# A change to a kernel

A Trainium2 kernel in raw Bass. Each change is traced through the code before it is run; then its result is given, and at the end why.

## The inputs

The reference program's inputs, by name, type and shape:

~~~text
L0_attn_a_x: float32 [4, 1024, 128]
L0_attn_a_Wk: float32 [128, 128]
L0_attn_a_Wq: float32 [128, 128]
L0_attn_a_Wv: float32 [128, 128]
L0_attn_a_Wo: float32 [128, 128]
L0_attn_a_bo: float32 [128]
L0_attn_a_kln_w: float32 [8]
L0_attn_a_kln_b: float32 [8]
L0_attn_a_qln_w: float32 [8]
L0_attn_a_qln_b: float32 [8]
L0_attn_b_ternary_factor_u: float32 [1024, 128]
L0_attn_b_ternary_factor_v: float32 [1024, 128]
L0_ffn_ln1_g: float32 [128]
L0_ffn_ln1_b: float32 [128]
L0_ffn_attn_w: float32 [128, 128]
L0_ffn_ln2_g: float32 [128]
L0_ffn_ln2_b: float32 [128]
L0_ffn_gate_w: float32 [8, 128]
L0_ffn_gate_proj: float32 [8, 512, 128]
L0_ffn_up_proj: float32 [8, 512, 128]
L0_ffn_down_proj: float32 [8, 128, 512]
~~~

## The kernel

This version passes the check below. Parts that the changes do not touch are left out, as marked.

~~~python
from contextlib import ExitStack
import concourse.bass as bass
from concourse import mybir
F32 = mybir.dt.float32
F32R = mybir.dt.float32r
BF16 = mybir.dt.bfloat16
U32 = mybir.dt.uint32
I32 = mybir.dt.int32
ALU = mybir.AluOpType
ACT = mybir.ActivationFunctionType
AX = mybir.AxisListType
P = 128
BATCH, SEQ, DIM = 4, 1024, 128
TILES = SEQ // P
ALL = BATCH * TILES
HALF = 512
EPS = 1e-5
HEADS, HD = 16, 8
GROUP = 4
GROUPS = HEADS // GROUP
# ... lines 21 to 27 left out
GTOK = 4
# ... lines 29 to 49 left out
    def __init__(self, eng, sem, base=0):
        self.eng, self.sem, self.base, self.n = eng, sem, base, 0
# ... lines 52 to 55 left out
def row_moments(dve, link, stats, mean, spread, work, tiles, spread_twice=None):
    even, odd = stats[:, 0:tiles, 1], stats[:, 0:tiles, 4]
    link(dve.tensor_tensor(mean, even, odd, ALU.add))
    link(dve.tensor_tensor(work, even, odd, ALU.subtract))
    link(dve.scalar_tensor_tensor(out=work, in0=work, scalar=0.25, in1=work, op0=ALU.mult, op1=ALU.mult))
    link(dve.tensor_tensor(spread, stats[:, 0:tiles, 2], stats[:, 0:tiles, 5], ALU.add))
    link(dve.scalar_tensor_tensor(out=spread, in0=spread, scalar=1.0 / DIM, in1=work, op0=ALU.mult, op1=ALU.add))
    link(dve.tensor_scalar(mean, mean, 0.5, None, ALU.mult))
    if spread_twice is not None:
        link(dve.tensor_scalar(spread_twice, spread, 1.0 + EPS, EPS * EPS, ALU.mult, ALU.add))
    return dve.tensor_scalar(spread, spread, EPS, None, ALU.add)
# ... lines 67 to 98 left out
def setup_phase(nc, d, k):
    with ExitStack() as ctx, ExitStack() as phase:
# ... lines 101 to 103 left out
        def sem(name):
            sems.append(ctx.enter_context(nc.semaphore(name)))
            return sems[-1]
# ... lines 107 to 150 left out
        def _(act):
            act.wait_ge(first_spread, 1)
            act.activation(k["a_dev"][:, :], k["a_spread"][:, :], ACT.Sqrt).then_inc(first_dev, 1)
# ... lines 154 to 202 left out
        def _(dve):
# ... lines 204 to 210 left out
            row_moments(dve, link, k["a_stats"], k["a_mean"][:, :], k["a_spread"][:, :], k["a_work"][:, :], TILES).then_inc(first_spread, 1)
# ... lines 212 to 214 left out
                dve.tensor_scalar(k["a_z"][:, t, :], k["x"][:, t * DIM:(t + 1) * DIM], k["a_mean"][:, t:t + 1], k["a_rstd"][:, t:t + 1],
                                  ALU.subtract, ALU.mult)
# ... lines 217 to 222 left out
            dve.tensor_reduce(head_sums[:, :], by_head, AX.X, ALU.add).then_inc(centre, 1)
# ... lines 224 to 261 left out
def attention_phase(nc, d, k):
    RINGS = 6
    HALVES_OF = 2
    HALF_T = TILES // HALVES_OF
# ... lines 266 to 268 left out
    UNITS_BATCH = GROUPS * (SCORE_UNITS + MAX_UNITS + 4 + 2 + 2) + 2 + TILES + 2 + 2
    EARLY = ALL // HALVES
# ... lines 271 to 277 left out
    with ExitStack() as ctx, ExitStack() as phase:
        def sb(name, shape, dt=F32):
            return ctx.enter_context(nc.sbuf_tensor(name, shape, dt))
        sems = []
# ... lines 282 to 288 stand in the diff
        spare = sb("a_spare", [P, SQUARES + SCALES])
        qk_sq = spare[:, 0:SQUARES].rearrange("p (a t h s) -> p a t h s", a=2, t=TILES, h=HEADS)
        prob = [sb(f"a_prob{i}", [P, GROUP, SEQ]) for i in range(2)]
        qk_var = sb("a_qk_var", [P, 2, TILES, HEADS])
        qk_rstd = spare[:, SQUARES:].rearrange("p (a t h) -> p a t h", a=2, t=TILES)
        qk_dev = qk_var
        v_next = sb("a_v_next", [P, TILES, HEADS, HD])
        v1, q_st, k_st = k["v1"], k["q_st"], k["k_st"]
        qT, kT, qmT = ([sb(f"a_{n}{i}", [P, SEQ], F32R) for i in range(c)] for n, c in (("qT", 2), ("kT", 1), ("qmT", 2)))
        maxima, first_max = sb("a_maxima", [P, TILES, GROUP]), sb("a_first_max", [P, HALF_T, GROUP])
        masked_out = [sb(f"a_masked_out{i}", [P, HALF]) for i in range(MASKED_OUTS)]
        oT = sb("a_oT", [P, SEQ])
        o_den = sb("a_o_den", [P, TILES, GROUP])
        o_tok = sb("a_o_tok", [P, TILES, HEADS, HD])
        o_tokT = sb("a_o_tokT", [P, SEQ])
        proj = k["a_proj"]
        steps = sb("a_steps", [P, TILES])
# ... lines 306 to 311 stand in the diff
        def after_rows(start, width):
            return spare[:, EARLY * ROW + start:EARLY * ROW + start + width]
# ... lines 314 to 331 left out
        x_in, rows_clear, link_sem, var_ready, dev_ready, z_ready, stack_ready, shift_ready = (
            sem(n) for n in ("a_x_in", "a_rows_clear", "a_link", "a_var_ready", "a_dev_ready", "a_z_ready", "a_stack_ready", "a_shift_ready"))
        squares_ready, rstd_ready, scaled_done, affine_done, v_ready = (
# ... lines 335 to 340 stand in the diff
        second_var, second_dev, second_scaled, chosen_ready, places_ready = (
            sem(n) for n in ("a_second_var", "a_second_dev", "a_second_scaled", "a_chosen_ready", "a_places_ready"))
        queries_rounded, queries_ready = sem("a_queries_rounded"), sem("a_queries_ready")
        unit_full, kept, weighed, o_free = (sem(n) for n in ("a_unit_full", "a_kept", "a_weighed", "a_o_free"))
# ... lines 345 to 351 left out
        SCORES = [(pieces, h) for pieces in SCORE_PIECES for h in range(GROUP)]
        MAXES = [(pieces, (h + GROUP // 2) % GROUP) for pieces in MAX_PIECES for h in range(GROUP)]
# ... lines 354 to 358 left out
        MAXES_LOW = 12
        PROB_AT = {(0, 0): (0, 0), (0, 1): (0, 0), (1, 0): (1, 0), (1, 1): (1, 0), (2, 0): (0, 2 * P), (2, 1): (0, 0), (3, 0): (0, P),
# ... lines 361 to 366 stand in the diff
        HEAD_AT = {(0, 12): 0, (0, 20): 1, (0, 28): 2, (1, 4): 3, (1, 13): 4, (1, 22): 5}
        ONCE_AT = {(0, 0): ("half_moments", 0), (0, 5): ("half_dev", 0), (0, 8): ("half_scales", 0), (1, 33): ("second_moments", 0),
# ... lines 369 to 372 left out
        def early_steps(stage, i):
            if (stage, i) in ONCE_AT:
                yield ONCE_AT[stage, i]
            if stage == 0 and i in (10, 14, 18, 22):
                yield "plain_rows", (10, 14, 18, 22).index(i)
            for what, after in (("head_product", 8), ("head_turn", 4), ("head_rows", 0)):
                if (stage, i - after) in HEAD_AT:
                    yield what, HEAD_AT[stage, i - after]
            if stage == 1 and i in (31, 33, 35, 37):
                yield "add_rows", (i - 31) // 2
            if stage == 2 and 10 <= i < 10 + EARLY and i % 2 == 0:
                yield "keep_rows", i // 2 - 5
            if (stage, i) in SENT_AT[0:EARLY_SENDS]:
                yield "send", SENT_AT.index((stage, i))
        def sequence(g, prev, prep, follows, stage=None):
            two_ahead, first = prep or g < HALVES_OF, follows and not prev
            begin, end, made = 6 if first else 0, 37, 0
            for i in range(SCORE_UNITS):
                yield "score", i
                if prev and follows and i == 0:
                    yield "spread_high", 0
                if g == 1 and i == 0:
                    yield "stack_keys", 3
                    yield "stack_queries", 3
                if first and i in (1, 3):
                    for n in range(HALVES_OF):
                        yield ("next_keys", "next_queries")[i // 2], n
                if prev and i == 3:
                    yield "turn_high", 0
                if prev and i == 5:
                    for n in WEIGHED_LATE:
                        yield "weigh", n
                if prev and i == 9:
                    yield "empty_out", 0
                if two_ahead and i in (24, 31, 33, 35):
                    yield ("keys", "queries")[i // 33], (24, 31, 33, 35).index(i) % HALVES_OF
                if two_ahead and i == LOW_KEYS_DONE + 1:
                    yield "spread_low", 0
                if follows and begin <= i <= end:
                    upto = -(-MAX_UNITS * (i - begin + 1) // (end - begin + 1))
                    for n in range(made, upto):
                        yield "max", n
                        if n == MAXES_LOW - 1:
                            yield "shift", 0
                    made = upto
                    if i == end:
                        yield "shift", 1
                for n in WEIGHED_AFTER.get(i, ()):
                    yield "weigh", n
                if prev and i == 17:
                    for n in range(HALVES_OF):
                        yield "turn_out", n
# ... lines 425 to 441 stand in the diff
                if prev and g == 0 and 32 <= i <= 36:
                    yield ("add_x", 0) if i == 32 else ("out_stats", i - 33)
                if follows and i == 21:
                    yield "turn_low", 0
                if stage is not None:
                    yield from early_steps(stage, i)
        def stage_of(b, g):
            G = GROUPS * b + g - (GROUPS * BATCH - HEAD_STAGES)
            return G if G >= 0 else None
        def opening():
            for n in range(MAX_UNITS):
                yield "max", n
                if n == MAXES_LOW - 1:
                    yield "shift", 0
            yield "turn_low", 0
            yield "shift", 1
# ... lines 458 to 481 left out
        def _(sp):
            for nb in range(1, BATCH):
                sp.dma_start(k["x"][:, nb * TILES * DIM:(nb + 1) * TILES * DIM].rearrange("p (n e) -> p n e", e=DIM),
                             d["x"][nb].rearrange("(n p) e -> p n e", p=P)).then_inc(x_in, 16)
# ... lines 486 to 490 left out
            def spread(G, half):
# ... lines 492 to 539 left out
        def _(pe):
# ... lines 541 to 551 left out
            def turn_z(u, nb, tiles):
                if nb:
                    pe.wait_ge(z_ready, nb)
                return turn_tiles(u, lambda t: z[:, t, :], tiles)
            def project(u, t, z_made=()):
# ... lines 557 to 559 left out
            def turn_keys(u, nb, g, n):
                pe.wait_ge(stack_ready, GROUPS * nb + g + 1)
                return turn_tiles(u, heads_of(k_st, g), tiles_of(n))
            def turn_queries(u, nb, g, n):
                pe.wait_ge(queries_ready, GROUPS * nb + g + 1)
                return turn_tiles(u, heads_of(q_st, g), tiles_of(n))
            def maxima_unit(u, G, n, stacks=()):
# ... lines 567 to 569 left out
                if n in KEYS_FROM:
                    pe.wait_ge(k_spread[KEYS_FROM.index(n)], 16 * GROUP * (G + 1))
# ... lines 572 to 586 left out
            def weigh(u, b, g, j, made):
                G = GROUPS * b + g
# ... lines 589 to 635 left out
            def group(u, b, g, prev, prep, follows, shifted, stacks, high=None):
                G = GROUPS * b + g
# ... lines 638 to 681 left out
            z_made = {tiles[0]: turn_z(u, 0, tiles) for tiles in OPENING_TILES}
            for t in range(TILES):
                project(u, t, (z_made[t],) if t in z_made else ())
# ... lines 685 to 702 left out
            for g in (1, 2, 3):
                shifted, stacks = group(u, b, g, True, False, g < GROUPS - 1, shifted, stacks)
            for n in WEIGHED_LATE:
                weigh(u, b, GROUPS - 1, n, u.n)
            normed = [turn_out(u, GROUPS * BATCH - 1, n) for n in range(HALVES_OF)]
            turned = [turn_tokens(u, n, normed[n]) for n in range(HALVES_OF)]
            for n in range(HALVES_OF):
# ... lines 710 to 723 stand in the diff
                u.wait_full(act)
                act.copy(zT[:, tiles[0] * P:(tiles[-1] + 1) * P], src[:, 0:len(tiles) * P]).then_inc(u.free(), 1)
            def projected(u, t):
                src = u.next()
                u.wait_full(act)
                act.copy(qk[:, t, :, :, :].rearrange("p a h s -> p (a h s)"), src[:, 0:2 * DIM])
                act.copy(v_next[:, t, :, :].rearrange("p h s -> p (h s)"), src[:, 2 * DIM:3 * DIM]).then_inc(u.free(), 1)
                return u.n
            def values(u, made):
                for n in made:
                    u.wait_emptied(act, n)
# ... lines 735 to 749 left out
            def head_rows(i):
                act.wait_ge(half_scaled, 1)
                twice = half_columns(0)[2].start
                for j, t in enumerate(range(*STEPS[i])):
                    ins = act.activation(head_norm[:, j * DIM:(j + 1) * DIM], k["x"][:, t * DIM:(t + 1) * DIM], ACT.Identity,
                                         bias=k["x_away"][:, t:t + 1], scale=k["x_rstd"][:, twice + t:twice + t + 1])
# ... lines 756 to 767 left out
            def group(u, b, g, prev, prep, follows, projects=()):
                G, ahead = GROUPS * b + g, (g + 1) % GROUPS
                for what, n in sequence(g, prev, prep, follows, stage_of(b, g)):
# ... lines 771 to 774 left out
                    elif what == "empty_out":
                        empty_out(G - 1)
                        if g == 0:
                            values(u, projects)
                    elif what == "turn_tokens":
                        empty(u, half_of(o_tokT, n))
                    elif what == "turn_z":
                        empty_z(u, range(n * HALF_T, (n + 1) * HALF_T))
                    elif what == "project":
                        projects = (*projects, projected(u, n))
                    elif what == "keys":
                        empty(u, half_of(kT[0], n))
                    elif what == "queries":
                        empty(u, half_of(qT[g % 2], n))
                    elif what == "turn_high":
                        empty(u, half_of(qmT[g % 2], 1))
# ... lines 791 to 797 stand in the diff
                        act.wait_ge(half_var, 1)
                        half_deviations(act, k, 0).then_inc(half_dev, 1)
                    elif what == "head_rows":
# ... lines 801 to 805 left out
                    elif what == "second_dev":
                        act.wait_ge(second_var, 1)
                        act.activation(rstd2, spread2, ACT.Sqrt).then_inc(second_dev, 1)
                    elif what == "keep_rows":
                        keep_rows(n)
                return projects
            u = Units(0, 0)
            for tiles in OPENING_TILES:
                empty_z(u, tiles)
            made = [projected(u, t) for t in range(TILES)]
            first_head_dev()
            act.wait_ge(cleared, 1)
            values(u, made[-RINGS:])
            for i in range(4):
                empty(u, half_of((kT, qT)[i // HALVES_OF][0], i % HALVES_OF))
            head_dev(0, slice(GROUP, HEADS))
# ... lines 822 to 832 left out
            for g in (1, 2, 3):
                group(u, b, g, True, False, g < GROUPS - 1)
            empty_out(GROUPS * BATCH - 1)
# ... lines 836 to 839 left out
        def _(pool):
            def square(nb, a, heads=slice(0, HEADS)):
                one = qk[:, :, a, heads, :]
                pool.tensor_tensor(qk_sq[:, a, :, heads, :], one, one, ALU.mult).then_inc(squares_ready, 1)
# ... lines 844 to 850 stand in the diff
                    pool.wait_ge(scaled_done, 4 * nb + 2 * (1 - a) + i + 1)
                    pool.tensor_tensor(one, one, w, (ALU.mult, ALU.add)[i]).then_inc((scaled_done, affine_done)[i], 1)
            def stack_keys(nb, g):
                heads = slice(g * GROUP, (g + 1) * GROUP)
                key, ks = qk[:, :, 1, heads, :], k_st[:, :, heads, :]
                pool.wait_ge(affine_done, 2 * nb + 1)
                pool.tensor_copy(ks[:, :, :, 0:HD].bitcast(F32R), key).then_inc(rounded, 1)
                pool.wait_ge(rounded, GROUPS * nb + g)
                pool.tensor_tensor(ks[:, :, :, 2 * HD:3 * HD].bitcast(F32R), key, ks[:, :, :, 0:HD], ALU.subtract)
                pool.tensor_copy(ks[:, :, :, HD:2 * HD], ks[:, :, :, 0:HD]).then_inc(stack_ready, 1)
            def stack_queries(nb, g):
                heads = slice(g * GROUP, (g + 1) * GROUP)
                query, qs = qk[:, :, 0, heads, :], q_st[:, :, heads, :]
                pool.wait_ge(affine_done, 2 * nb + 2)
                pool.memset(qs[:, :, :, 3 * HD:3 * HD + 2], 0.0)
                pool.tensor_copy(qs[:, :, :, 0:HD].bitcast(F32R), query).then_inc(queries_rounded, 1)
                pool.wait_ge(queries_rounded, GROUPS * nb + g)
                pool.tensor_tensor(qs[:, :, :, HD:2 * HD].bitcast(F32R), query, qs[:, :, :, 0:HD], ALU.subtract)
                pool.tensor_copy(qs[:, :, :, 2 * HD:3 * HD], qs[:, :, :, 0:HD]).then_inc(queries_ready, 1)
            def keep(u, G, j, made):
                u.wait_emptied(pool, made)
                pool.tensor_tensor(steps[:, j:j + 1], ones_column, ones_column, ALU.add)
                at, off = prob_of(j, j * P)
                mine = at[:, :, j * P - off:(j + 1) * P - off]
                pool.affine_select(out=mine, in_=mine, compare_op=ALU.is_ge, fill=0.0, base=0, pattern=[[0, GROUP], [1, P]],
# ... lines 876 to 880 left out
            def plain_rows(g):
# ... lines 882 to 884 left out
                pool.tensor_tensor(own, xs, over_row(k["x_mean"][:, mine]), ALU.subtract).then_inc(plain_part, 1)
                pool.wait_ge(plain_part, g + 1)
                pool.tensor_tensor(own, own, over_row(k["x_rstd"][:, mine]), ALU.mult).then_inc(plain_done, 1)
# ... lines 888 to 900 left out
            def group(u, b, g, prev, prep, follows, projects=()):
                G = GROUPS * b + g
                for what, n in sequence(g, prev, prep, follows, stage_of(b, g)):
# ... lines 904 to 910 left out
                    elif what == "project":
                        u.next()
                        projects = (*projects, u.n)
# ... lines 914 to 930 left out
                return projects
# ... lines 932 to 935 left out
            for a in (1, 0):
                square(0, a, slice(GROUP, HEADS))
            for a in (1, 0):
                affine(0, a, slice(GROUP, HEADS))
            pool.wait_ge(cleared, 2)
            for g in (1, 2):
                stack_keys(0, g)
                stack_queries(0, g)
# ... lines 944 to 952 left out
            for g in (1, 2, 3):
                group(u, b, g, True, False, g < GROUPS - 1)
            pool.wait_ge(k["sent", "f1"][0], 16 * EARLY_SENDS)
        @block.vector
        def _(dve):
# ... lines 958 to 986 stand in the diff
                for made in range(3 + TILES - RINGS, 3 + TILES):
                    u.wait_emptied(dve, made)
                for a in range(2):
                    one = qk[:, :, a, heads, :]
                    ins = dve.tensor_tensor(qk_sq[:, a, :, heads, :], one, one, ALU.mult)
                link(ins)
                for a in range(2):
                    ins = dve.tensor_reduce(qk_var[:, a, :, heads], qk_sq[:, a, :, heads, :], AX.X, ALU.add)
                link(ins)
                var = qk_var[:, :, :, heads]
                dve.tensor_scalar(var, var, 1.0 / HD, EPS, ALU.mult, ALU.add).then_inc(first_var, 1)
                dve.wait_ge(first_dev, 1)
                link(dve.reciprocal(qk_rstd[:, :, :, heads], qk_dev[:, :, :, heads]))
                for a in range(2):
                    one = qk[:, :, a, heads, :]
                    ins = dve.tensor_tensor(one, one, qk_rstd[:, a, :, heads].unsqueeze(3).broadcast_to(rows), ALU.mult)
                link(ins)
                for i in range(2):
                    for a in range(2):
                        one = qk[:, :, a, heads, :]
# ... lines 1007 to 1009 left out
            def stack_first(link):
                heads = slice(0, GROUP)
                key, query = qk[:, :, 1, heads, :], qk[:, :, 0, heads, :]
                ks, qs = k_st[:, :, heads, :], q_st[:, :, heads, :]
# ... lines 1014 to 1019 left out
                dve.memset(qs[:, :, :, 3 * HD:3 * HD + 2], 0.0).then_inc(queries_ready, 1)
# ... lines 1021 to 1041 left out
            def shift(u, link, g, n, made):
                u.wait_emptied(dve, made)
                mine, heads = slice(n * HALF_T, (n + 1) * HALF_T), slice(g * GROUP, (g + 1) * GROUP)
# ... lines 1045 to 1048 left out
                dve.scalar_tensor_tensor(out=lo.bitcast(F32R), in0=maxima[:, mine, :], scalar=-1.0, in1=hi,
                                         op0=ALU.mult, op1=ALU.subtract).then_inc(shift_ready, 1)
            def normalise(u, link, g, n):
# ... lines 1052 to 1056 left out
                dve.tensor_tensor(o_tok[:, mine, g * GROUP:(g + 1) * GROUP, :], o[:, :, :, 0:HD],
                                  o_den[:, mine, :].unsqueeze(3).broadcast_to([P, HALF_T, GROUP, HD]), ALU.mult).then_inc(u.free(), 1)
# ... lines 1059 to 1105 left out
            def second_moments(u, link, made):
# ... lines 1107 to 1109 left out
                row_moments(dve, link, k["stats"][:, 0:EARLY, :], mean2, spread2, k["x_work"][:, :], EARLY).then_inc(second_var, 1)
                _, plain, twice = half_columns(0)
                link(dve.tensor_tensor(slope, k["x_rstd"][:, plain], k["x_dev"][:, twice], ALU.mult))
# ... lines 1113 to 1183 left out
            def early_table(link):
# ... lines 1185 to 1187 left out
                link(dve.tensor_reduce(expert_sum, at_block, AX.X, ALU.add))
                dve.tensor_scalar(k["early_code"][:, :], expert_sum, -1.0, float(EXPERTS + 1), ALU.mult, ALU.add)
                dve.tensor_scalar(k["early_expert"][:, :], expert_sum[0:1, :], -1.0, None, ALU.add)
            def group(u, link, b, g, prev, prep, follows, masked_by, head_made=()):
                ahead, projected = (g + 1) % GROUPS, []
                for what, n in sequence(g, prev, prep, follows, stage_of(b, g)):
                    if what == "max":
                        made = maxima_unit(u, n, masked_by)
                    elif what == "next_keys":
                        dve.wait_ge(k_spread[n], 16 * GROUP)
# ... lines 1198 to 1202 left out
                    elif what == "turn_out":
                        normalise(u, link, (g - 1) % GROUPS, n)
                    elif what == "project_out":
                        projected.append(add_out(u, link, b - 1, n))
                    elif what == "add_x":
                        add_x(u, link, b - 1, projected)
                    elif what == "out_stats":
                        out_stats(b - 1, n)
# ... lines 1211 to 1223 stand in the diff
                        dve.wait_ge(half_dev, 1)
                        half_scales(dve, link, k, 0).then_inc(half_scaled, 1)
                    elif what == "head_turn":
# ... lines 1227 to 1250 left out
            dve.memset(v1[:, :, :, HD:HD + 1], 1.0).then_inc(cleared, 1)
            dve.memset(q_st[:, :, :, :], 0.0).then_inc(cleared, 1)
            dve.wait_ge(cleared, 2)
# ... lines 1254 to 1261 stand in the diff
                if what == "max":
                    made = maxima_unit(u, n, masked_by)
                elif what == "shift":
# ... lines 1265 to 1279 left out
            made = tuple(n - UNITS_BATCH for n in made)
            for g in (1, 2, 3):
                made = group(u, link, b, g, True, False, g < GROUPS - 1, masked_by, made)
            for n in range(HALVES_OF):
                normalise(u, link, GROUPS - 1, n)
# ... lines 1285 to 1288 left out
def moe_phase(nc, d, k, name, first_time, out_dram=None):
# ... lines 1290 to 1296 left out
    HALF_TILES = ALL // HALVES
# ... lines 1298 to 1304 left out
    with ExitStack() as ctx, ExitStack() as phase:
# ... lines 1306 to 1308 left out
        def sem(n):
            sems.append(ctx.enter_context(nc.semaphore(f"{name}_{n}")))
            return sems[-1]
# ... lines 1312 to 1360 left out
        link_sem, stats_done, var_ready, dev_ready, scale_ready = (
            sem(n) for n in ("link", "stats_done", "var_ready", "dev_ready", "scale_ready"))
# ... lines 1363 to 1404 left out
        def landing(a, g):
            side, at = (h, g) if not a else (flat_rows[g // 2], g % 2)
            return side[:, at * TOP * COLS:(at + 1) * TOP * COLS]
        @block.sync
        def _(sp):
# ... lines 1410 to 1431 left out
            def bring_back(a):
# ... lines 1433 to 1436 left out
                for g in range(HALF_GROUPS):
                    at = a * HALF_TILES + g * GTOK
                    sp.dma_start(landing(a, g).rearrange("p (t n e) -> p t n e", n=TOP, e=DIM),
                                 rows[:, at:at + GTOK, :, :]).then_inc(landed[a * HALF_GROUPS + g], 16)
# ... lines 1441 to 1477 left out
        def _(pe):
# ... lines 1479 to 1488 left out
            def head(a):
# ... lines 1490 to 1499 left out
                for i, g in enumerate(mine):
# ... lines 1501 to 1504 left out
                    for j in range(PAIRS):
                        if q:
                            pe.wait_ge(product_free, PAIRS * (q - 1) + j + 1)
                        for t in range(2):
                            at = (2 * j + t) * P
# ... lines 1510 to 1520 left out
            if first_time:
# ... lines 1522 to 1524 left out
                for i in range(FACTOR_PARTS):
# ... lines 1526 to 1529 left out
                    for j in range(HALF // DIM):
                        at = i * HALF + j * DIM
# ... lines 1532 to 1599 left out
        def _(act):
            def normalise(g):
# ... lines 1602 to 1605 left out
                for t in range(GTOK):
                    at = g * GTOK + t
# ... lines 1608 to 1610 left out
            def keep_rows(a):
                act.wait_ge(second_scaled, a)
                for g in groups(a):
                    for t in range(GTOK):
                        at, mine = g * GTOK + t, g * GTOK + t - a * HALF_TILES
# ... lines 1616 to 1625 left out
            def head(a):
# ... lines 1627 to 1642 left out
                act.wait_ge(var_ready, 2 * a)
                act.activation(dev2[:, :], spread2[:, :], ACT.Sqrt).then_inc(dev_ready, 1)
# ... lines 1645 to 1650 left out
            act.wait_ge(var_ready, 1)
            half_deviations(act, k, 1).then_inc(dev_ready, 1)
# ... lines 1653 to 1682 left out
            if first_time:
                act.wait_ge(var_ready, 3)
                act.activation(k["x_dev"][:, tiles(0)], k["x_dev"][:, tiles(0)], ACT.Sqrt).then_inc(dev_ready, 1)
        @block.gpsimd
        def _(pool):
            def plain_rows(g):
# ... lines 1689 to 1692 left out
                pool.tensor_tensor(own, xs, means, ALU.subtract).then_inc(centred, 1)
# ... lines 1694 to 1729 left out
        def _(dve):
# ... lines 1731 to 1741 left out
            def weight_low(c):
                e, mat, cols = chunk(c)
                dve.wait_ge(weight_hi, c + 1)
                dve.tensor_tensor(w_lo[mat][:, cols], out[c % 2][:, :], w_hi[mat][:, cols].bitcast(F32), ALU.subtract).then_inc(weight_free, 1)
            def head(a):
# ... lines 1747 to 1763 left out
                row_moments(dve, link, k["stats"][:, tiles(a), :], mean2[:, :], spread2[:, :], work2[:, :], HALF_TILES).then_inc(var_ready, 1)
                values, (_, plain, twice) = logits[:, tiles(a), :], half_columns(a)
                link(dve.tensor_tensor(slope[:, :], k["x_rstd"][:, plain], k["x_dev"][:, twice], ALU.mult))
# ... lines 1767 to 1769 left out
                dve.wait_ge(dev_ready, 2 * a)
# ... lines 1771 to 1780 left out
            def late_moments():
                dve.wait_ge(last_stats, 1)
                half_moments(dve, link, k, 1).then_inc(var_ready, 1)
            def late_scales():
                dve.wait_ge(dev_ready, 1)
# ... lines 1786 to 1897 left out
            dve.tensor_tensor(second[:, :], second[:, :], best[:, :], ALU.subtract).then_inc(gap_ready, 1)
            def rows_in(b):
# ... lines 1900 to 1909 left out
                dve.tensor_tensor(t_lo[turn][:, :], t32[turn][:, :], t_hi[turn][:, :].bitcast(F32), ALU.subtract).then_inc(t_lo_ready, 1)
# ... lines 1911 to 1923 left out
            def token_stats(t):
                dve.wait_ge(token_done, t + 1)
                stats_of(k["x"], t)
# ... lines 1927 to 1968 left out
            if first_time:
                dve.wait_ge(token_done, HALF_TILES)
                link(stats_of(k["x"], HALF_TILES - 1))
                row_moments(dve, link, k["stats"][:, tiles(0), :], k["x_mean"][:, tiles(0)], k["x_dev"][:, tiles(0)], k["x_work"][:, :],
                            HALF_TILES).then_inc(var_ready, 1)
                dve.wait_ge(dev_ready, 3)
                dve.reciprocal(k["x_rstd"][:, tiles(0)], k["x_dev"][:, tiles(0)])
# ... lines 1976 to 1983 left out
def message_phase(nc, k):
# ... lines 1985 to 1991 left out
    LATE = ALL // HALVES
# ... lines 1993 to 2001 left out
    with ExitStack() as ctx, ExitStack() as phase:
# ... lines 2003 to 2005 left out
        def sem(n):
            sems.append(ctx.enter_context(nc.semaphore(f"m_{n}")))
            return sems[-1]
        def ps(n, width):
            return ctx.enter_context(nc.psum_tensor(f"m_{n}", [P, width], F32))
        mean, spread, work, dev, rstd = (sb(n, [P, ALL]) for n in ("mean", "spread", "work", "dev", "rstd"))
# ... lines 2012 to 2051 left out
        link_sem, var_ready, dev_ready, z_ready, z_full, zT_high, zT_ready = (
            sem(n) for n in ("link", "var_ready", "dev_ready", "z_ready", "z_full", "zT_high", "zT_ready"))
# ... lines 2054 to 2100 left out
        def first(n):
# ... lines 2102 to 2104 left out
        def at(c, number):
# ... lines 2106 to 2115 left out
        def _(sp):
# ... lines 2117 to 2133 left out
            def bring_back(g):
                rows = k["back_rows"][0:DUMP, :].rearrange("(t p n) e -> p t n e", p=P, n=TOP)
                at = LATE + g * GTOK
                sp.dma_start(landing[g % 2][:, :, :, :], rows[:, at:at + GTOK, :, :]).then_inc(landed[g % 2], 16)
# ... lines 2138 to 2159 left out
        def _(pe):
            def turn_z(b):
                for i in range(2):
                    if b:
                        pe.wait_ge(msg_added, 2 * (b * CH - 3) + i + 1)
                    pe.wait_ge(z_ready, 2 * b + i + 1)
# ... lines 2166 to 2353 left out
        def _(act):
            def deviation(i):
                mine = slice(i * LATE, (i + 1) * LATE)
                act.wait_ge(var_ready, i)
                act.activation(dev[:, mine], spread[:, mine], ACT.Sqrt).then_inc(dev_ready, 1)
# ... lines 2359 to 2435 left out
            def body(b, c, n, p):
# ... lines 2437 to 2450 left out
                if routed_at(b, c, SECOND_AT + 1):
                    act.wait_ge(second_var, 1)
                    act.activation(rstd2[:, :], spread2[:, :], ACT.Sqrt).then_inc(second_dev, 1)
# ... lines 2454 to 2477 left out
        def _(pool):
            def low_factors(m, p):
                pool.wait_ge(uv_taken, 2 * m + 2)
                pool.tensor_tensor(own_lo[p][:, :], uv32[:, :], own_hi[p][:, :].bitcast(F32), ALU.subtract).then_inc(lo_ready, 1)
# ... lines 2482 to 2498 left out
            def plain_rows(g):
# ... lines 2500 to 2502 left out
                pool.tensor_tensor(own, xs, over_row(k["x_mean"][:, mine]), ALU.subtract).then_inc(plain_part, 1)
                pool.wait_ge(plain_part, g + 1)
                pool.tensor_tensor(own, own, over_row(k["x_rstd"][:, mine]), ALU.mult).then_inc(plain_done, 1)
# ... lines 2506 to 2532 left out
        def _(dve):
            flat_stats = k["stats"][:, :, :].rearrange("p t s -> p (t s)")
            link = Link(dve, link_sem)
            def moments(i):
                mine = slice(i * LATE, (i + 1) * LATE)
                row_moments(dve, link, k["stats"][:, mine, :], mean[:, mine], spread[:, mine], work[:, mine], LATE).then_inc(var_ready, 1)
            def scale(i):
                mine = slice(i * LATE, (i + 1) * LATE)
                dve.wait_ge(dev_ready, i)
# ... lines 2542 to 2558 left out
            def normalise(b):
# ... lines 2560 to 2564 left out
                for t in range(TILES):
# ... lines 2566 to 2568 left out
                    if t % 4 == 3:
                        ins.then_inc(z_ready, 1)
            def low_z(b):
                for i in range(2):
                    dve.wait_ge(zT_high, 2 * b + i + 1)
                    dve.tensor_tensor(permuted(zT_lo[:, :], i), natural(unit[i][:, :]), permuted(zT_hi[:, :].bitcast(F32), i),
                                      ALU.subtract).then_inc(zT_ready, 1)
            def weights(m, c, p):
# ... lines 2577 to 2581 left out
                dve.tensor_tensor(w_lo[p][:, :], src, w_hi[p][:, :].bitcast(F32), ALU.subtract).then_inc(w_ready, 1)
# ... lines 2583 to 2588 left out
            def empty_targets(n):
                dve.wait_ge(v2_high, n + 1)
                dve.tensor_tensor(v2T_lo[:, :], v2_ps[:, :], v2T_hi[:, :].bitcast(F32), ALU.subtract).then_inc(v2_taken, 1)
            def empty_sources(n, g):
                dve.wait_ge(v1_high, 2 * n + g + 1)
                cols = slice(g * 2 * P, (g + 1) * 2 * P)
                dve.tensor_tensor(v1T_lo[:, cols], v1_ps[:, cols], v1T_hi[:, cols].bitcast(F32), ALU.subtract).then_inc(v1_taken, 1)
# ... lines 2596 to 2635 left out
            def second_moments():
                dve.wait_ge(head_stats, len(STEPS))
                row_moments(dve, link, k["stats"][:, 0:EARLY, :], mean2[:, :], spread2[:, :], k["x_work"][:, :], EARLY).then_inc(second_var, 1)
                _, plain, twice = half_columns(0)
                link(dve.tensor_tensor(slope[:, :], k["x_rstd"][:, plain], k["x_dev"][:, twice], ALU.mult))
# ... lines 2641 to 2873 left out
~~~

## The check

Each version is built for the chip and then run in the instruction-level simulator with its race detector on. The run must end, and the outputs must be finite and agree with the reference within bounds. A version can fail by a data race, a semaphore race, a deadlock, NaN or inf, wrong values, a read of memory that it has not written, or a refusal by the build. The simulator fills memory that was never written with NaN and refuses most reads of bytes that still belong to an earlier tile. The race detector takes semaphore waits and drains, with what follows from them, as order. Queue order serves between TensorE's matmuls and transposes, except in the row-tile case below; on another engine it does not order a compute instruction's write after an earlier compute instruction's read, whatever the distance. It also counts as data races, when nothing orders them, two engines on one PSUM bank and 32-partition quadrant, reads included; two matmuls from different row tiles of one tiling mode into one bank and quadrant; and two Pool instructions in which different Q7 cores both read or both write the same 16 partitions, the cores being counted from each operand's start partition. A wait on an engine's compute instruction covers its earlier compute instructions. Most reads of SBUF or PSUM bytes last written under another tensor's name are refused, padding included.

## Change 1, to the kernel above

~~~diff
--- before.py
+++ after.py
@@ -282,7 +282,7 @@
         def sem(name):
             sems.append(ctx.enter_context(nc.semaphore(name)))
             return sems[-1]
-        stats, mean, spread, work, dev, rstd, z = (k[n] for n in ("a_stats", "a_mean", "a_spread", "a_work", "a_dev", "a_rstd", "a_z"))
+        z = k["a_z"]
         zT = sb("a_zT", [P, SEQ])
         qk = sb("a_qk", [P, TILES, 2, HEADS, HD])
         SQUARES, SCALES = 2 * TILES * HEADS * HD, 2 * TILES * HEADS
@@ -306,6 +306,8 @@
         k_apart = [k[f"k_apart{i}"] for i in range(2)]
         ones_column = k["ones"][:, 0:1]
         OPENING_TILES = (range(0, 2), range(2, 4), range(4, 8))
+        later_mean, later_rstd = k["x_mean"][:, TILES:], k["x_rstd"][:, TILES:ALL]
+        later_dev, later_work = k["x_dev"][:, TILES:ALL], k["x_dev"][:, ALL + TILES:2 * ALL]
         flat_z = z[:, :, :].rearrange("p t e -> p (t e)")
         head_norm, head_normT = (flat_z[:, i * STEP_TILES * DIM:(i + 1) * STEP_TILES * DIM] for i in range(2))
         early = spare[:, 0:EARLY * ROW].rearrange("p (t e) -> p t e", e=ROW)
@@ -335,6 +337,7 @@
             sem(n) for n in ("a_squares_ready", "a_rstd_ready", "a_scaled_done", "a_affine_done", "a_v_ready"))
         cleared, other_cleared = sem("a_cleared"), sem("a_other_cleared")
         first_var, first_dev, rounded = sem("a_first_var"), sem("a_first_dev"), sem("a_rounded")
+        token_var, token_dev_ready = sem("a_token_var"), sem("a_token_dev_ready")
         half_stats, half_var, half_dev, half_scaled = (sem(n) for n in ("a_half_stats", "a_half_var", "a_half_dev", "a_half_scaled"))
         plain_part, plain_done, early_summed, rows_kept, head_normed, head_taken, head_stats = (
             sem(n) for n in ("a_plain_part", "a_plain_done", "a_early_summed", "a_rows_kept", "a_head_normed", "a_head_taken", "a_head_stats"))
@@ -361,6 +364,8 @@
                    (3, 1): (1, 0), (4, 1): (1, HALF), (5, 1): (0, P), (6, 1): (1, 2 * P), (7, 1): (1, P)}
         WEIGHED_AFTER = {15: (0,), 20: (1,), 27: (2,), 32: (3,), 36: (4,), 39: (5,)}
         WEIGHED_LATE = (6, 7)
+        STATS_AT = tuple(range(8, 32, 2))
+        PROJECT_AT = (14, 16, 18, 21, 23, 26, 29, 31)
         def prob_of(j, q0):
             buffer, off = PROB_AT[j, q0 // HALF]
             return prob[buffer], off
@@ -425,17 +430,20 @@
                 if prev and g == 0 and i in (23, 29):
                     for n in range(HALVES_OF):
                         yield ("turn_tokens", "project_out")[i == 29], n
+                if first and i in STATS_AT:
+                    yield "token_stats", STATS_AT.index(i)
+                if first and i in (33, 35, 37):
+                    yield ("token_moments", "token_dev", "token_rstd")[(33, 35, 37).index(i)], 0
                 if prep and g == 1:
-                    if i in (1, 3, 5):
-                        yield ("token_stats", "token_dev", "token_norm")[i // 2], 0
-                    if i in (13, 15):
-                        yield "turn_z", i // 15
-                    if i in (21, 23, 26, 29):
-                        for n in range(2):
-                            yield "project", 2 * (21, 23, 26, 29).index(i) + n
-                if prep and g == 2 and i in (0, 2, 5, 7, 9, 10, 12, 20, 21):
-                    yield {0: ("square", 1), 2: ("square", 0), 5: ("square_sums", 0), 7: ("head_dev", 0), 9: ("head_rstd", 0),
-                           10: ("affine", 1), 12: ("stack_keys", 0), 20: ("affine", 0), 21: ("stack_queries", 0)}[i]
+                    if i in (1, 3, 5, 7):
+                        yield "token_norm", i // 2
+                    if i in (10, 12):
+                        yield "turn_z", i // 12
+                    if i in PROJECT_AT:
+                        yield "project", PROJECT_AT.index(i)
+                if prep and g == 2 and i in (0, 2, 5, 6, 7, 9, 10, 12, 14, 20, 21):
+                    yield {0: ("square", 1), 2: ("square", 0), 5: ("square_sums", 1), 6: ("square_sums", 0), 7: ("head_dev", 0), 9: ("head_rstd", 1),
+                           10: ("affine", 1), 12: ("stack_keys", 0), 14: ("head_rstd", 0), 20: ("affine", 0), 21: ("stack_queries", 0)}[i]
                 if prep and g in (3, 0) and prev and i == 12:
                     for what in ("stack_keys", "stack_queries"):
                         yield what, (g + 2) % GROUPS
@@ -710,14 +718,14 @@
                 project_out(u, n, turned[n])
         @block.scalar
         def _(act):
-            def token_dev(nb):
-                act.wait_ge(var_ready, 2 * nb)
-                act.activation(dev[:, :], spread[:, :], ACT.Sqrt).then_inc(dev_ready, 1)
+            def token_dev():
+                act.wait_ge(token_var, 1)
+                act.activation(later_dev, later_dev, ACT.Sqrt).then_inc(token_dev_ready, 1)
             def first_head_dev():
                 act.wait_ge(first_var, 1)
                 act.activation(qk_dev[:, :, :, 0:GROUP], qk_var[:, :, :, 0:GROUP], ACT.Sqrt).then_inc(first_dev, 1)
             def head_dev(nb, heads=slice(0, HEADS)):
-                act.wait_ge(var_ready, 2 * nb + 1)
+                act.wait_ge(var_ready, 2 * nb + 2)
                 act.activation(qk_dev[:, :, :, heads], qk_var[:, :, :, heads], ACT.Sqrt).then_inc(dev_ready, 1)
             def empty_z(u, tiles):
                 src = u.next()
@@ -791,7 +799,7 @@
                     elif what in ("next_keys", "next_queries", "max", "turn_out", "project_out"):
                         u.next()
                     elif what == "token_dev":
-                        token_dev(b + 1)
+                        token_dev()
                     elif what == "head_dev":
                         head_dev(b + 1)
                     elif what == "half_dev":
@@ -844,7 +852,7 @@
             def affine(nb, a, heads=slice(0, HEADS)):
                 one = qk[:, :, a, heads, :]
                 rows = [P, TILES, heads.stop - heads.start, HD]
-                pool.wait_ge(rstd_ready, nb + 1)
+                pool.wait_ge(rstd_ready, 2 * nb + 2 - a)
                 pool.tensor_tensor(one, one, qk_rstd[:, a, :, heads].unsqueeze(3).broadcast_to(rows), ALU.mult).then_inc(scaled_done, 1)
                 for i in range(2):
                     w = k["ln_rows"][:, (2 * a + i) * HD:(2 * a + i + 1) * HD].unsqueeze(1).unsqueeze(1).broadcast_to(rows)
@@ -958,29 +966,31 @@
             flat_stats = k["stats"][:, :, :].rearrange("p t s -> p (t s)")
             def x_tile(nb, t):
                 return k["x"][:, ds((nb * TILES + t) * DIM, DIM)]
-            def token_stats(link, nb):
-                if not (isinstance(nb, int) and nb == 0):
+            def token_stats(n):
+                if n == 0:
                     dve.wait_ge(x_in, 16 * (BATCH - 1))
-                for t in range(TILES):
-                    ins = dve.bn_stats(stats[:, t, :], x_tile(nb, t))
-                link(ins)
-                row_moments(dve, link, stats, mean[:, :], spread[:, :], work[:, :], TILES).then_inc(var_ready, 1)
-            def token_norm(link, nb):
-                dve.wait_ge(dev_ready, 2 * nb)
-                link(dve.reciprocal(rstd[:, :], dev[:, :]))
-                for t in range(TILES):
-                    ins = dve.tensor_scalar(z[:, t, :], x_tile(nb, t), mean[:, t:t + 1], rstd[:, t:t + 1], ALU.subtract, ALU.mult)
-                ins.then_inc(z_ready, 1)
-            def square_sums(link, nb, heads=slice(0, HEADS)):
-                dve.wait_ge(squares_ready, 2 * nb + 2)
-                for a in range(2):
-                    ins = dve.tensor_reduce(qk_var[:, a, :, heads], qk_sq[:, a, :, heads, :], AX.X, ALU.add)
-                link(ins)
-                var = qk_var[:, :, :, heads]
+                for t in range(TILES + 2 * n, TILES + 2 * n + 2):
+                    ins = dve.bn_stats(k["stats"][:, t, :], k["x"][:, t * DIM:(t + 1) * DIM])
+                return ins
+            def token_moments(link):
+                row_moments(dve, link, k["stats"][:, TILES:, :], later_mean, later_dev, later_work, ALL - TILES).then_inc(token_var, 1)
+            def token_rstd(link):
+                dve.wait_ge(token_dev_ready, 1)
+                link(dve.reciprocal(later_rstd, later_dev))
+            def token_norm(nb, n):
+                for t in range(2 * n, 2 * n + 2):
+                    at = nb * TILES + t
+                    ins = dve.tensor_scalar(z[:, t, :], x_tile(nb, t), k["x_mean"][:, at:at + 1], k["x_rstd"][:, at:at + 1], ALU.subtract, ALU.mult)
+                if n == TILES // 2 - 1:
+                    ins.then_inc(z_ready, 1)
+            def square_sums(link, nb, a, heads=slice(0, HEADS)):
+                dve.wait_ge(squares_ready, 2 * nb + 2 - a)
+                link(dve.tensor_reduce(qk_var[:, a, :, heads], qk_sq[:, a, :, heads, :], AX.X, ALU.add))
+                var = qk_var[:, a, :, heads]
                 dve.tensor_scalar(var, var, 1.0 / HD, EPS, ALU.mult, ALU.add).then_inc(var_ready, 1)
-            def head_rstd(nb, heads=slice(0, HEADS)):
-                dve.wait_ge(dev_ready, 2 * nb + 1)
-                dve.reciprocal(qk_rstd[:, :, :, heads], qk_dev[:, :, :, heads]).then_inc(rstd_ready, 1)
+            def head_rstd(nb, a, heads=slice(0, HEADS)):
+                dve.wait_ge(dev_ready, nb + 1)
+                dve.reciprocal(qk_rstd[:, a, :, heads], qk_dev[:, a, :, heads]).then_inc(rstd_ready, 1)
             def first_group(u, link):
                 heads = slice(0, GROUP)
                 rows = [P, TILES, GROUP, HD]
@@ -1211,13 +1221,19 @@
                     elif what in ("score", "keys", "queries", "turn_low", "turn_high", "turn_tokens", "turn_z", "project"):
                         u.next()
                     elif what == "token_stats":
-                        token_stats(link, b + 1)
+                        ins = token_stats(n)
+                        if n == len(STATS_AT) - 1:
+                            link(ins)
+                    elif what == "token_moments":
+                        token_moments(link)
+                    elif what == "token_rstd":
+                        token_rstd(link)
                     elif what == "token_norm":
-                        token_norm(link, b + 1)
+                        token_norm(b + 1, n)
                     elif what == "square_sums":
-                        square_sums(link, b + 1)
+                        square_sums(link, b + 1, n)
                     elif what == "head_rstd":
-                        head_rstd(b + 1)
+                        head_rstd(b + 1, n)
                     elif what == "half_moments":
                         half_sums(link)
                     elif what == "half_scales":
@@ -1254,8 +1270,10 @@
             u.n += 3 + TILES
             first_group(u, link)
             stack_first(link)
-            square_sums(link, 0, slice(GROUP, HEADS))
-            head_rstd(0, slice(GROUP, HEADS))
+            for a in (1, 0):
+                square_sums(link, 0, a, slice(GROUP, HEADS))
+            for a in (1, 0):
+                head_rstd(0, a, slice(GROUP, HEADS))
             u.n += 4
             masked_by = []
             for what, n in opening():
~~~

### Trace

1. The diff, in order.
- Attention names: `stats, mean, spread, work, dev, rstd` go, `z` stays.
- New views `later_mean`, `later_rstd`, `later_dev`, `later_work` on `x_mean`, `x_rstd`, `x_dev`.
- New semaphores `a_token_var`, `a_token_dev_ready`.
- New tuples `STATS_AT` (12 entries) and `PROJECT_AT` (8 entries).
- `sequence`: token statistics move to the first group; in g == 1 norms go to i = 1, 3, 5, 7, `turn_z` from 13/15 to 10/12, and `project` from 21.. to 14..; in g == 2 `square_sums` and `head_rstd` split by `a`.
- Scalar: `token_dev` waits on `token_var`; `head_dev` waits `var_ready` at 2*nb + 2.
- Pool: `affine` waits `rstd_ready` at 2*nb + 2 - a.
- Vector: statistics, moments, norms, sums and reciprocals rewritten; dispatch and opening follow.

2. Are the head counts right? `square` runs a = 1 then a = 0, so for nb = 0 `squares_ready` reaches 1 then 2; `square_sums` waits 2*nb + 2 - a, which is 1 then 2. For nb = 3 it is 7 then 8. Each sum increments `var_ready`: 2 for nb = 0, 8 for nb = 3, as `head_dev` asks. The removed token moments no longer count there. `dev_ready` is now raised once a batch, and `head_rstd` asks nb + 1. `rstd_ready` rises 1, 2 and affine asks 1 for keys, 2 for queries. These match.

3. `qk_dev = qk_var` is rooted in place. Can the next batch's `square_sums` overwrite it while an earlier reciprocal reads? Pool passes `rstd_ready` before it issues the next squares, and the Vector engine waits on those squares. That chain closes the question. The same chain orders `qk_rstd`, since Pool's affine precedes the next `square`.

4. Token statistics: n = 0 covers tiles 8 and 9 after `x_in` reaches 48; n = 5 covers 18 and 19; n = 11 covers 30 and 31. The last `bn_stats` is linked, and earlier ones are covered by a wait on it. `row_moments` then takes 24 tiles, with 24 columns in `later_dev` and `later_work` (x_dev 8..31 and 40..63). The width of `x_dev` is not printed. The allocation of `x_mean` is not printed either.

5. Moments at i = 33 raise `token_var`; Scalar at 35 roots `later_dev`; Vector at 37 waits `token_dev_ready` and links the reciprocal. Norms in group 1 read columns 8..15 for nb = 1 and 24..31 for nb = 3. The three steps of `first` happen once, so the count 1 suffices. `half_moments` writes `x_mean` only in the head stages; seen stage numbers put those near the end, while the last norm is at b = 2, g = 1. `out_stats` writes the previous batch's rows after the linked reads. The Python test `G >= 0` on `b` gives no sign of a register index, so `at:at + 1` is an ordinary slice.

6. Norms: n = 0 handles z tiles 0 and 1, n = 3 handles 6 and 7 and raises `z_ready`. `turn_z` waits nb, and that completion covers the earlier norms. Units: two transposes and eight projections per batch are unchanged, and every engine reads the same `sequence`, so ring numbering stays common.

7. The moved projection writes `qk`. Who last reads it? In g == 1 at i = 0 the sequence yields `"stack_keys", 3` and `"stack_queries", 3`. Pool reads `qk[:, :, 1, heads, :]` and `qk[:, :, 0, heads, :]` for heads 12..15 in all eight tiles, including `pool.tensor_tensor(qs[:, :, :, HD:2 * HD].bitcast(F32R), query, ...)`. At i = 14 Scalar now runs `act.copy(qk[:, t, :, :, :]...)` for t = 0, whose 2*DIM columns include those heads. It waits only on `u.wait_full(act)`, hence on PE.

8. Does PE learn of Pool's stack first? `turn_keys` waits `stack_ready` 4*nb + g + 1 and `turn_queries` the like for queries, but their events stand at i = 24, 31, 33, 35. The remaining Pool-to-PE path in the printed names is `kept`. `WEIGHED_AFTER` puts this group's first weigh at i = 15, followed by 20. Formerly project 0 stood at i = 21, behind both weighs; Pool's masks for this group come after the i = 0 stacks, so a wait there covers those reads. At i = 14 that first weigh has not been issued.

9. Could the late weighs at i = 5 cover it? They use tiles 6 and 7 of the previous group. Pool's ending goes straight from `group(u, b, g, True, False, g < GROUPS - 1)` to the final `sent` wait, with no mask after the last group, although PE still weighs 6 and 7 there. So each group's masks are issued inside that group, ahead of the next group's i = 0 stacks, and `kept` for them says nothing of the new stacks.

10. Could Scalar have learned otherwise? Tile 2's probabilities overwrite tile 0's in buffer 0 (`(2, 0): (0, 2 * P)`) and so need weigh 0, which is later. `token_norm` and `turn_z` depend on Vector and earlier units; `shift` is Vector work. Lines 557 to 559 of `project`, the body of `weigh` and Pool's score branch are left out, so an explicit wait there cannot be excluded, but the diff adds none.

11. The same Pool operands in later projections: t = 1 at i = 16 comes after weigh 0, so order returns. The exposed pair is tile 0, in every batch with `prep`. The Trainium skill's overview page says engines run independently unless a semaphore joins them, so distance of fourteen units orders nothing.

12. Early `values`: `v_next` is read at g == 0, i = 9, a group before the new write, with PE's weighs between them; the move from 21 to 14 stays behind those. `zT` at i = 10 likewise follows the prior batch's projections.

13. Weighing: the counters, shapes and statistics agree. The riskiest access, and the one left open, is Scalar's write of `qk` tile 0 at i = 14 against Pool's reads for group 3. The forecast is a data race at the first prepared batch; the reservation is the unseen PE lines.

Verdict before the run: it fails with a data race (chance of passing: 40 in 100).

### Result

The version failed with a data race.

~~~text
RaceCondition: Single-core race (core 0)
WRITE(a_qk) without proper synchronization with prior op READ(a_qk) which is Pool instruction #63, but this WRITE is only synchronized with Pool instructions through #61.
Prior Instruction I-7268 :  PL TensorTensor wait:S[a_rounded]>=3 out=[dt.float32r@k_st_set+400:[[4096, 128], [512, 8], [32, 4], [1, 8]]] in=[dt.float32@a_qk_set+224:[[2048, 128], [256, 8], [1, 32]], dt.float32@k_st_set+384:[[4096, 128], [512, 8], [32, 4], [1, 8]]] op=AluOpType.subtract 
Current Instruction I-5643 : ACT TensorCopy wait:S[a_unit_full]>=181 out=[dt.float32@a_qk_set:[[2048, 128], [1, 256]]] in=[dt.float32@a_bank0_set:[[512, 128], [1, 256]]] 
~~~

## Trying a fix

Steps 7 and 8 found it: `a_qk_set+224` is key heads 12 to 15, `S[a_rounded]>=3` is `stack_keys` for group 3, and Scalar's copy waits only on `a_unit_full`. Scalar must wait for the later query stack, whose completion covers every stacked read; delaying projections would only rely on weighing.

~~~diff
--- before.py
+++ after.py
@@ -790,4 +790,6 @@
                         empty_z(u, range(n * HALF_T, (n + 1) * HALF_T))
                     elif what == "project":
+                        if n == 0:
+                            act.wait_ge(queries_ready, GROUPS * (b + 1))
                         projects = (*projects, projected(u, n))
                     elif what == "keys":
~~~

At group 1 `queries_ready` reaches 4 * (b + 1) with Pool's last copy for group 3, which follows both stacks, so the wait covers key and query reads before tile 0 and all later tiles. The stacks stand at i = 0, ahead of anything that needs this projection, so a deadlock is unlikely. The next increment follows the projections. The main risk is a second fault in the unprinted lines that this race hid. Chance of passing: 83 in 100.

The patched version passed the check.

The run confirms that a wait on `queries_ready` before project 0 orders Scalar's copies after Pool's group 3 reads; the patched version was not run on a chip. The patch cures the fault. It gives up only the overlap of Scalar's work from project 0 on with these stacks; the early `PROJECT_AT` stays. Starting `PROJECT_AT` behind weigh 0 is another place to mend, untried. The run does not test the key and query reads apart.

## Why change 1 failed

The check's wait rule decides: a wait on an engine's compute instruction covers its earlier compute instructions, and distance in the schedule orders nothing. Before the change, project 0 stood at i = 21, behind the weighs at 15 and 20, which likely carried Pool's `kept` through PE; the body of `weigh` is not printed. A chip would be exposed too: by the Trainium skill's overview, engines are ordered only by semaphores, so the keys could be overwritten before they are stacked.

The trace in hindsight. The forecast was right, by the real cause. Step 7 found the pair, and steps 8 and 9, which hold, showed that the weighs could not order it. The message names the keys' subtract; step 7 quoted the queries' one, which is likely exposed as well (not run alone).

Steps 8 to 11 leaned on left-out bodies of `weigh`, `project` and Pool's score branch. The failing run settles step 10's reservation, since no unseen wait covered the read. Step 11's claim that t = 1 is ordered again is not tested by the repair: its wait at `n == 0` stands ahead of Scalar's later copies too, so it orders them whether or not weigh 0 does. The patched version also clears the counts, views and statistics of steps 2 to 6 under this check.

To carry over. When a write is moved earlier in an interleaved schedule, list the other engine's last reads of that buffer and find the semaphore that carried their completion; if it came through an event now behind the write, the order is gone unless another wait ahead of the write carries it.
